# A change to a kernel

A Trainium2 kernel in raw Bass. Each change is traced through the code before it is run; then its result is given, and at the end why.

## The inputs

From the reference program:

~~~python
kernel_name = 'mk_dlrm_tower_d1_rec_r8_7016a3'
~~~

The reference program's inputs, by name, type and shape:

~~~text
dense_ctx: float32 [1024, 16]
ids: int32 [1024, 39]
tbl_0: float32 [1250, 16]
tbl_1: float32 [1000, 16]
tbl_2: float32 [12500, 16]
tbl_3: float32 [1250, 16]
tbl_4: float32 [125000, 16]
tbl_5: float32 [12500, 16]
tbl_6: float32 [1250, 16]
tbl_7: float32 [1250, 16]
tbl_8: float32 [1250, 16]
tbl_9: float32 [1250, 16]
tbl_10: float32 [1000, 16]
tbl_11: float32 [1250, 16]
tbl_12: float32 [1000, 16]
tbl_13: float32 [125000, 16]
tbl_14: float32 [1000, 16]
tbl_15: float32 [125000, 16]
tbl_16: float32 [1250, 16]
tbl_17: float32 [1250, 16]
tbl_18: float32 [12500, 16]
tbl_19: float32 [125000, 16]
tbl_20: float32 [12500, 16]
tbl_21: float32 [12500, 16]
tbl_22: float32 [1250, 16]
tbl_23: float32 [1000, 16]
tbl_24: float32 [1250, 16]
tbl_25: float32 [1000, 16]
tbl_26: float32 [1250, 16]
tbl_27: float32 [125000, 16]
tbl_28: float32 [12500, 16]
tbl_29: float32 [1000, 16]
tbl_30: float32 [1000, 16]
tbl_31: float32 [1000, 16]
tbl_32: float32 [12500, 16]
tbl_33: float32 [1250, 16]
tbl_34: float32 [1250, 16]
tbl_35: float32 [125000, 16]
tbl_36: float32 [125000, 16]
tbl_37: float32 [1250, 16]
tbl_38: float32 [1000, 16]
W_top1: float32 [272, 512]
b_top1: float32 [512]
W_top2: float32 [512, 256]
b_top2: float32 [256]
W_top3: float32 [256, 1]
L0_rec_w0: float32 [39, 39, 128]
L0_rec_w1: float32 [39, 64, 128]
L0_rec_w2: float32 [39, 64, 128]
L0_rec_b0: float32 [128]
L0_rec_b1: float32 [128]
L0_rec_b2: float32 [128]
~~~

## The kernel

This version passes the check below. Parts that the changes do not touch are left out, as marked.

~~~python
from contextlib import ExitStack
import concourse.bass as bass
from concourse import mybir
F32 = mybir.dt.float32
F32R = mybir.dt.float32r
I32 = mybir.dt.int32
ALU = mybir.AluOpType
ACT = mybir.ActivationFunctionType
AX_X = mybir.AxisListType.X
P = 128
FIELDS = 39
DIM = 16
BATCH = 1024
SIZE = 128
HALF = SIZE // 2
TILE = 512
SAMPLES = TILE // DIM
TILES = BATCH // SAMPLES
GROUPS = P // FIELDS
GP = GROUPS * FIELDS
SLOTS = -(-SAMPLES // GROUPS)
LAST_SLOTS = SAMPLES - (GROUPS - 1) * SLOTS
ROTATIONS = FIELDS // 2 + 1
C0 = -(-ROTATIONS // GROUPS)
C0_ROWS = [GP] * C0
C1 = -(-FIELDS // 2)
C1_ROWS = [P] * C1
MIDDLE = slice(P // 4, 3 * P // 4)
UNIT = 4
NATIVE, OWN, POOL, STACKED = range(4)
UNITS = {
# ... lines 32 to 37 left out
SPLIT = [3, 12, 8]
SPREAD = {"b": (0, 4), "a": (12, 16), "c": (8, 12), "d": (4, 8), "e": (16, C1)}
SLICE = {"1a": "b", "1b": "a", "1c": "c", "1d": "d", "1e": "e",
         "2a": "a", "2b": "b", "2c": "c", "2d": "d", "2e": "e"}
START, END = "start", "end"
FORMED = (["0a", "0b", "1a", "1b", "1c", "1d", "1e"],
          ["0a", "0b", "2b", "2a", "2c", "2d", "1a", "1b", "2e", "1c", "1d", "1e"],
          ["2b", "2a", "2d", "2c", "2e"])
HIGHS = (["0a", "1b", "1c", "1d", "1s"],
         ["0a", "2b", "2d", "1b", "2s", "1c", "1d", "1s"],
         ["2b", "2d", "2s"])
OWN_LOWS = (["0a", "1c", "1s"],
            ["0a", "2s", "1c", "1s"],
            ["2s"])
POOL_LOWS = (["1b", "1d"],
             ["2b", "2d", "1b", "1d"],
             ["2b", "2d"])
TAKEN = (["0b", "0a", "1a", "1b", "1c", "1e", "1d", "1s"],
         ["0b", "0a", "2a", "2c", "2b", "1a", "2d", "2e", "2s", "1b", "1c", "1e", "1d", "1s"],
         ["2a", "2c", "2b", "2d", "2e", "2s"])
RING = 4
POOL_RING = 2
def count(steps, t, unit=None, kinds=range(4), ago=0):
    start, turn, end = steps
    def of_kinds(units):
        return sum(UNITS[u][0] in kinds for u in units)
    def upto(units):
        return of_kinds(units[:units.index(unit) + 1]) if unit else 0
    if t is START:
        return upto(start)
    if t is END:
        return of_kinds(start) + of_kinds(turn) * (TILES - 1 - ago) + upto(turn if ago else end)
    return of_kinds(start) + upto(turn) - of_kinds(turn) * ago + t * of_kinds(turn)
def slot(t, unit):
    return (count(FORMED, t if t is START or t is END else 0, unit) - 1) % RING
assert len(FORMED[1]) % RING == 0
assert [UNITS[u][0] for u in FORMED[0][1 - RING:]] == [UNITS[u][0] for u in FORMED[1][1 - RING:]]
H1 = 512
H2 = 256
CTX = 16
TOP_LOADS = 11
M1 = H1 // P
M2 = H2 // P
BANK = 512
NH = BATCH // BANK
Z_COLS = (slice(0, BANK), slice(BANK, BATCH - SAMPLES), slice(BATCH - SAMPLES, BATCH))
def tower(nc, table, ids, offsets, ctx_t, w0a, w0b, w1, w2, b0, b1, b2, wt1, bt1, wt2, bt2, wt3, out):
    with ExitStack() as ctx:
        def sb(name, shape, dt=F32):
            return ctx.enter_context(nc.sbuf_tensor(name, shape, dt))
        def sem(name):
            return ctx.enter_context(nc.semaphore(name))
        x0_dram = nc.dram_tensor("x0_rows", [1 + TILES * 2 * FIELDS, TILE], F32, kind="Internal").ap()
        ids_sb = sb("ids_sb", [GP, TILES * SLOTS], I32)
        offsets_sb = sb("offsets_sb", [GP, SLOTS], I32)
        rows_sb = sb("rows_sb", [GP, SLOTS], I32)
        gathered = sb("gathered", [GP, SLOTS * DIM])
        leaving = sb("leaving", [GP, SLOTS * DIM])
        x0_rep = sb("x0_rep", [GP, TILE])
        prod = sb("prod", [P, RING, UNIT, TILE])
        own_hi = sb("own_hi", [P, UNIT, TILE], F32R)
        own_lo = sb("own_lo", [P, UNIT, TILE], F32R)
        pool_hi = sb("pool_hi", [P, POOL_RING, UNIT, TILE], F32R)
        pool_lo = sb("pool_lo", [P, POOL_RING, UNIT, TILE], F32R)
        stacked = sb("stacked", [P, TILE], F32R)
# ... lines 103 to 125 left out
        bt2_sb = sb("bt2_sb", [P, M2])
        def staged(slot, rows, chunks):
            return prod[0:rows, slot, :, :].rearrange("p u n -> p (u n)")[:, 0:chunks * SIZE].rearrange(
                "p (c s) -> p c s", s=SIZE)
        w1_staged, w2_staged, w0b_staged = staged(0, P, SPLIT[1]), staged(1, P, SPLIT[2]), staged(2, GP, C0)
        ws_staged = staged(3, P, 2)
        with ExitStack() as passing:
            x0_rot = passing.enter_context(
                nc.sbuf_tensor("x0_rot", [GP, C0, TILE], F32))
            x0_spread = passing.enter_context(
                nc.sbuf_tensor("x0_spread", [P, C1, TILE], F32))
# ... lines 137 to 150 left out
            "p (c n) -> p c n", c=M1) for x in (pool_hi, pool_lo))
        wt1c_hi = x0_rep[0:3 * CTX, :].bitcast(F32R)
        h2 = prod[:, 1, :, :].rearrange("p (m h) n -> p m h n", h=NH)
        y = prod[0:1, 0, 0:NH, :]
        ps = ctx.enter_context(nc.psum_tensor("ps", [P, 8, BANK], F32))
        ps0, ps1, ps2 = (ps[:, i, :] for i in range(3))
        rep_ps = ps[0:GP, 3, :]
        x1 = ps[:, 4, :]
        x2 = ps[:, 5, :]
        BANKS1 = ((6, 7, 3, 4), (0, 1, 5, 2))
        BANKS2 = ((6, 7), (3, 4))
        BANKS3 = (6, 3)
        ids_loaded = sem("ids_loaded")
        rows_ready = sem("rows_ready")
        rows_seen = sem("rows_seen")
        tile_gathered = sem("tile_gathered")
        leaving_ready = sem("leaving_ready")
        x0_written = sem("x0_written")
        rep_loaded = sem("rep_loaded")
        rep_ready = sem("rep_ready")
        rot_loaded = {unit: sem("rot_loaded_" + unit) for unit in ("0a", "0b")}
        spread_loaded = {letter: sem("spread_loaded_" + letter) for letter in SPREAD}
        w0_loaded = sem("w0_loaded")
        w0b_loaded = sem("w0b_loaded")
# ... lines 175 to 179 left out
        wlo_ready = sem("wlo_ready")
        biases_loaded = sem("biases_loaded")
        top_loaded = sem("top_loaded")
        prod_ready = sem("prod_ready")
        half_ready = sem("half_ready")
        hi_ready = sem("hi_ready")
        own_lo_ready = sem("own_lo_ready")
        pool_lo_ready = sem("pool_lo_ready")
        used = {NATIVE: sem("native_used"), OWN: sem("own_used"), POOL: sem("pool_used"),
                STACKED: sem("stacked_used")}
        x1_ready = sem("x1_ready")
        x2_ready = sem("x2_ready")
        direct0_ready = sem("direct0_ready")
# ... lines 193 to 207 left out
        out_written = sem("out_written")
        def x0_rows(t, first, pattern):
            return bass.AP(tensor=x0_dram.tensor, offset=t * (2 * FIELDS * TILE) + (TILE + first), ap=pattern)
        block = ctx.enter_context(nc.Block())
        @block.gpsimd
        def _(pool):
            def low_parts(t, unit):
                _, first, end = UNITS[unit]
                i = POOL_LOWS[0 if t is START else 1].index(unit) % POOL_RING
                pool.wait_ge(hi_ready, count(HIGHS, t, unit))
                nc.gpsimd.tensor_tensor(pool_lo[:, i, 0:end - first, :], prod[:, slot(t, unit), 0:end - first, :],
                                        pool_hi[:, i, 0:end - first, :].bitcast(F32), ALU.subtract
                                        ).then_inc(pool_lo_ready, 1)
            def look_up(t):
                nc.gpsimd.tensor_tensor(rows_sb[:], ids_sb[:, bass.ds(t * SLOTS, SLOTS)], offsets_sb[:],
                                        ALU.add).then_inc(rows_ready, 1)
                pool.wait_ge(rows_ready, t + 1)
                pool.sem_inc(rows_seen, 1)
            def gather(first, end):
                for j in range(first, end):
                    nc.gpsimd.indirect_dma_start(
                        gathered[:, DIM * j:DIM * (j + 1)], None, table[:, :],
                        bass.IndirectOffsetOnAxis(ap=rows_sb[:, j:j + 1], axis=0),
                    ).then_inc(tile_gathered, 16)
            pool.wait_ge(ids_loaded, 32)
            look_up(0)
            gather(0, SLOTS)
            pool.wait_ge(leaving_ready, 1)
            look_up(1)
            gather(0, SLOTS)
            low_parts(START, "1b")
            pool.wait_ge(leaving_ready, 2)
            look_up(2)
            gather(0, 2)
            low_parts(START, "1d")
            gather(2, SLOTS)
            with pool.Fori(0, TILES - 3) as t:
                low_parts(t, "2b")
                pool.wait_ge(leaving_ready, t + 3)
                look_up(t + 3)
                gather(0, 1)
                low_parts(t, "2d")
                low_parts(t, "1b")
                gather(1, 3)
                low_parts(t, "1d")
                gather(3, SLOTS)
            with pool.Fori(TILES - 3, TILES - 1) as t:
                for unit in POOL_LOWS[1]:
                    low_parts(t, unit)
            for unit in POOL_LOWS[2]:
                low_parts(END, unit)
        @block.sync
        def _(sp):
            sp.dma_start(ids_sb[:], ids).then_inc(ids_loaded, 16)
            sp.dma_start(offsets_sb[:], offsets).then_inc(ids_loaded, 16)
            sp.dma_start(w0_sb[:], w0a).then_inc(w0_loaded, 16)
            sp.dma_start(w0b_staged, w0b).then_inc(w0b_loaded, 16)
            for i, w, w_staged, w_sb, loaded in ((1, w1, w1_staged, w1_sb, w1_loaded),
                                                 (2, w2, w2_staged, w2_sb, w2_loaded)):
                whole = w[0:(C1 - 1) * P, :].rearrange("(c p) s -> p c s", p=P)
                sp.dma_start(w_staged, whole[:, 0:SPLIT[i], :]).then_inc(loaded, 16)
                sp.dma_start(w_sb[:, :, :], whole[:, SPLIT[i]:, :]).then_inc(loaded, 16)
                for g in range(2):
                    sp.dma_start(ws_staged[HALF * g:HALF * (g + 1), i - 1, :], w[(C1 - 1) * P:, :]
                                 ).then_inc(ws_loaded, 16)
            for b, b_sb in ((b0, b0_sb), (b1, b1_sb), (b2, b2_sb)):
                sp.dma_start(b_sb[:], b.rearrange("(s a) -> s a", a=1)).then_inc(biases_loaded, 16)
            def write_x0(tile):
                sp.wait_ge(leaving_ready, tile + 1)
                for r in reversed(range(GROUPS)):
                    n = DIM * (SLOTS if r < GROUPS - 1 else LAST_SLOTS)
                    sp.dma_start(x0_rows(tile, r * SLOTS * DIM, [[TILE, FIELDS], [FIELDS * TILE, 2], [1, n]]),
                                 leaving[FIELDS * r:FIELDS * (r + 1), 0:n].unsqueeze(1).to_broadcast([FIELDS, 2, n])
                                 ).then_inc(x0_written, 16)
            def load_rotations(t):
                sp.dma_start(x0_rep[:, :], x0_rows(t, 0, [[TILE, FIELDS], [0, GROUPS], [1, TILE]])
                             ).then_inc(rep_loaded, 16)
                for unit in ("0a", "0b"):
                    _, c, end = UNITS[unit]
                    sp.dma_start(x0_rot[:, c:end, :],
                                 x0_rows(t, c * TILE, [[TILE, FIELDS], [C0 * TILE, GROUPS], [1, (end - c) * TILE]])
                                 ).then_inc(rot_loaded[unit], 16)
            def load_spread(t, letter):
                c, end = SPREAD[letter]
                if end == C1:
                    end -= 1
                    sp.dma_start(x0_spread[:, end, :], x0_rows(t, end * TILE, [[0, P], [1, TILE]])
                                 ).then_inc(spread_loaded[letter], 16)
                for rows, field in ((MIDDLE, c), (slice(0, P // 4), C1 + c), (slice(3 * P // 4, P), C1 + c)):
                    sp.dma_start(x0_spread[rows, c:end, :],
                                 x0_rows(t, field * TILE, [[0, rows.stop - rows.start], [1, (end - c) * TILE]])
                                 ).then_inc(spread_loaded[letter], 16)
            def reload_spread(t, letter):
                sp.wait_ge(prod_ready, count(FORMED, t, "2" + letter))
                load_spread(t + 1, letter)
            def reload_rotations(t, turn, ahead):
                sp.wait_ge(prod_ready, count(FORMED, turn, "0b"))
                sp.wait_ge(x0_written, 16 * GROUPS * t + 16 * GROUPS * (ahead + 1))
                load_rotations(t + ahead)
            write_x0(0)
            sp.wait_ge(x0_written, 16 * GROUPS)
            load_rotations(0)
            for letter in SPREAD:
                load_spread(0, letter)
            write_x0(1)
            for i in range(3):
                sp.dma_start(ctx_sb[CTX * i:CTX * (i + 1)], ctx_t).then_inc(top_loaded, 16)
                sp.dma_start(wt1c_sb[CTX * i:CTX * (i + 1)], wt1[2 * P:, :]).then_inc(top_loaded, 16)
            for dst, src in ((wt1_sb[:], wt1[0:2 * P, :].rearrange("(c p) n -> p c n", p=P)),
                             (wt2_sb[:], wt2.rearrange("(c p) n -> p c n", p=P)),
                             (wt3_sb[:], wt3), (bt1_sb[:], bt1), (bt2_sb[:], bt2)):
                sp.dma_start(dst, src).then_inc(top_loaded, 16)
            reload_rotations(0, START, 1)
            def reload(t):
                for letter in "bacd":
                    reload_spread(t, letter)
                write_x0(t + 2)
                reload_spread(t, "e")
                reload_rotations(t, t, 2)
            with sp.Fori(0, TILES - 2) as t:
                reload(t)
            for letter in SPREAD:
                reload_spread(TILES - 2, letter)
            sp.wait_ge(y_ready, NH)
            sp.dma_start(out.rearrange("(h b) a -> a h b", h=NH), y).then_inc(out_written, 16)
            sp.wait_ge(out_written, 16)
        @block.vector
        def _(dve):
# ... lines 336 to 340 left out
            for i, (w, w_hi, w_lo) in enumerate(((w0_sb[:, 0:SPLIT[0], :], w0_hi, w0_lo),
                                                 (w1_staged, w1_hi, w1_lo), (w2_staged, w2_hi, w2_lo),
                                                 (ws_staged[0:HALF], ws_hi[0:HALF], ws_lo))):
                dve.wait_ge(whi_ready, i + 1)
                nc.vector.tensor_tensor(w_lo[:], w, w_hi[:].bitcast(F32), ALU.subtract).then_inc(wlo_ready, 1)
            dve.wait_ge(wlo_ready, 4)
            def products(t, unit, chunk_rows, left, right, half=None):
                units = FORMED[0] if t is START else FORMED[1] + FORMED[2 if t is END else 1]
                place = len(units) - 1 - units[::-1].index(unit) - RING
                if place >= 0:
                    holder = units[place]
                    ago = int(t is not START and place < len(FORMED[1]))
                    if UNITS[holder][0] == NATIVE:
                        dve.wait_ge(used[NATIVE], count(TAKEN, t, holder, [NATIVE], ago))
                    elif UNITS[holder][0] == OWN:
                        dve.wait_ge(own_lo_ready, count(OWN_LOWS, t, holder, ago=ago))
                    else:
                        dve.wait_ge(pool_lo_ready, count(POOL_LOWS, t, holder, ago=ago))
                    if holder[1] == "e":
                        dve.wait_ge(own_lo_ready, count(OWN_LOWS, t, holder[0] + "s", ago=ago))
                _, first, end = UNITS[unit]
                end += unit[1] == "e"
# ... lines 363 to 366 left out
                for c, m in parts:
                    if m:
                        rows = chunk_rows[c]
                        last = nc.vector.tensor_tensor(prod[0:rows, slot(t, unit), c - first:c - first + m, :],
                                                       left(rows, c, m), right(rows, c, m), ALU.mult)
                last.then_inc(half_ready if half == 0 else prod_ready, 1)
            def low_parts(t, unit, rows=P):
                _, first, end = UNITS[unit]
                dve.wait_ge(hi_ready, count(HIGHS, t, unit))
                nc.vector.tensor_tensor(own_lo[0:rows, 0:end - first, :], prod[0:rows, slot(t, unit), 0:end - first, :],
                                        own_hi[0:rows, 0:end - first, :].bitcast(F32), ALU.subtract
                                        ).then_inc(own_lo_ready, 1)
            def stacked_low_parts(t, unit):
                dve.wait_ge(hi_ready, count(HIGHS, t, unit))
                nc.vector.tensor_tensor(stacked[HALF:P, :], prod[HALF:P, slot(t, unit[0] + "e"), UNIT - 1, :],
                                        stacked[HALF:P, :].bitcast(F32), ALU.subtract).then_inc(own_lo_ready, 1)
            def same(x):
                return lambda rows, c, m: x[0:rows, :].unsqueeze(1).to_broadcast([rows, m, TILE])
            def chunks_of(x):
                return lambda rows, c, m: x[0:rows, c:c + m, :]
            def layer0(t, tile):
                dve.wait_ge(rep_ready, tile + 1)
                for unit in ("0a", "0b"):
                    dve.wait_ge(rot_loaded[unit], 16 * (tile + 1))
                    products(t, unit, C0_ROWS, chunks_of(x0_rot), same(rep_ps))
                low_parts(t, "0a", GP)
            def form(t, tile, unit, x, half=None):
                letter = SLICE[unit]
                if x is x1:
                    dve.wait_ge(spread_loaded[letter], (64 if letter == "e" else 48) * (tile + 1))
                shift = SPREAD[letter][0] - UNITS[unit][1]
                products(t, unit, C1_ROWS, lambda rows, c, m: x0_spread[0:rows, c + shift:c + shift + m, :],
                         same(x), half)
            def form_first(t, tile):
                form(t, tile, "2a", x2, half=0)
                form(t, tile, "2b", x2)
                form(t, tile, "2a", x2, half=1)
            def sum_dims(z_out, src):
                return nc.vector.tensor_reduce(z_out, src.rearrange("p (b d) -> p b d", d=DIM), AX_X, ALU.add)
            def sum01(t):
                dve.wait_ge(direct0_ready, t + 1)
                dve.wait_ge(direct1_ready, t + 1)
                sum_dims(z[:, 0, bass.ds(t * SAMPLES, SAMPLES)], direct01[:, :]).then_inc(sum01_done, 1)
            def sum2(t):
                dve.wait_ge(direct2_ready, t + 2)
                sum_dims(z[:, 1, bass.ds(t * SAMPLES, SAMPLES)], direct2[:, :]).then_inc(sum2_done, 1)
            layer0(START, 0)
            dve.wait_ge(x1_ready, 2)
# ... lines 415 to 439 left out
            def low(dst, src, hi):
                return nc.vector.tensor_tensor(dst, src, hi.bitcast(F32), ALU.subtract)
            def z_low_parts(i):
                cols = Z_COLS[i]
                dve.wait_ge(z_hi_ready, i + 1)
                low(z_lo[:, :, cols], z[:, :, cols], z_hi[:, :, cols]).then_inc(z_lo_ready, 1)
# ... lines 446 to 459 left out
            def h1_low_parts(n):
                for m in range(M1):
                    dve.wait_ge(h1_hi_ready, 2 * (M1 * n + m + 1))
                    low(h1_lo[n][:, m, :], h1[:, m, :], h1_hi[n][:, m, :]).then_inc(h1_lo_ready, 1)
# ... lines 464 to 474 left out
        def _(pe):
            LAYERS = ((C0_ROWS, w0_sb, 0, w0_hi, w0_lo, ps0),
                      (C1_ROWS, w1_sb, SPLIT[1], w1_hi, w1_lo, ps1),
                      (C1_ROWS, w2_sb, SPLIT[2], w2_hi, w2_lo, ps2))
            def contract(t, unit):
# ... lines 480 to 490 left out
                else:
                    pe.wait_ge(own_lo_ready, count(OWN_LOWS, t, unit))
                if kind == STACKED:
                    nc.tensor.matmul(out_ps, ws_hi[:, layer - 1, :], stacked[:, :], start=start, stop=False)
                    mm = nc.tensor.matmul(out_ps, ws_lo[:, layer - 1, :], stacked[0:HALF, :], start=False, stop=stop)
                    mm.then_inc(used[STACKED], 1)
                    return
                i = (count(POOL_LOWS, t if t is START or t is END else 0, unit) - 1) % POOL_RING if kind == POOL else 0
                for c in range(first, end):
                    rows = slice(0, chunk_rows[c])
                    begin, finish = start and c == first, stop and c == end - 1
                    if unit == "2a" and c == first + UNIT // 2:
                        pe.wait_ge(prod_ready, count(FORMED, t, unit))
                    if kind == NATIVE:
                        mm = nc.tensor.matmul(out_ps, w_native[rows, c - native_first, :],
                                              prod[rows, slot(t, unit), c - first, :], start=begin, stop=finish)
                    else:
# ... lines 508 to 511 left out
                        mm = nc.tensor.matmul(out_ps, w_hi[rows, c, :], hi, start=False, stop=finish)
                mm.then_inc(used[kind], 1)
            pe.wait_ge(w0_ready, 1)
            pe.wait_ge(wlo_ready, 4)
            pe.wait_ge(w1_loaded, 32)
            pe.wait_ge(w2_loaded, 32)
            def keep_busy(n):
                for _ in range(n):
                    nc.tensor.matmul(ps[:, 6, :], w0_sb[:, 0, :], w0_sb[:, 0:TILE // SIZE, :].rearrange(
                        "p c s -> p (c s)"), start=True, stop=True)
            pe.wait_ge(x0_written, 16 * GROUPS)
            keep_busy(9)
            for unit in TAKEN[0]:
                if unit == "1a":
                    keep_busy(4)
                elif unit == "1b":
                    keep_busy(5)
                contract(START, unit)
            with pe.Fori(0, TILES - 1) as t:
                for unit in TAKEN[1]:
                    if unit == "0b":
                        pe.wait_ge(direct0_ready, t + 1)
                    elif unit == "2a":
                        pe.wait_ge(direct2_ready, t + 1)
                    elif unit == "1a":
                        pe.wait_ge(direct1_ready, t + 1)
                    contract(t, unit)
            def mlp1(n):
                cols = slice(BANK * n, BANK * (n + 1))
                for m in range(M1):
                    outs = slice(P * m, P * (m + 1))
                    bank = ps[:, BANKS1[n][m], :]
                    for c in range(2):
                        nc.tensor.matmul(bank, wt1_hi[:, c, outs], z_lo[:, c, cols], start=(c == 0), stop=False)
                        nc.tensor.matmul(bank, wt1_lo[:, c, outs], z_hi[:, c, cols], start=False, stop=False)
                        nc.tensor.matmul(bank, wt1_hi[:, c, outs], z_hi[:, c, cols], start=False, stop=False)
                    nc.tensor.matmul(bank, wt1c_parts[:, outs], ctx_parts[:, cols],
                                     start=False, stop=True).then_inc(h1_done, 1)
            def mlp2(n):
                for m in range(M2):
                    outs = slice(P * m, P * (m + 1))
                    bank = ps[:, BANKS2[n][m], :]
                    for c in range(M1):
                        pe.wait_ge(h1_lo_ready, M1 * n + (M1 if n == 0 else c + 1))
                        nc.tensor.matmul(bank, wt2_hi[:, c, outs], h1_lo[n][:, c, :], start=(c == 0), stop=False)
                        nc.tensor.matmul(bank, wt2_lo[:, c, outs], h1_hi[n][:, c, :], start=False, stop=False)
                        mm = nc.tensor.matmul(bank, wt2_hi[:, c, outs], h1_hi[n][:, c, :],
                                              start=False, stop=(c == M1 - 1))
                    mm.then_inc(h2_done, 1)
            def mlp3(n):
                for c in range(M2):
                    pe.wait_ge(h2_ready, M2 * n + c + 1)
                    mm = nc.tensor.matmul(ps[0:1, BANKS3[n], :], wt3_sb[:, c:c + 1], h2[:, c, n, :],
                                          start=(c == 0), stop=(c == M2 - 1))
                mm.then_inc(y_done, 1)
            pe.wait_ge(z_lo_ready, 1)
            pe.wait_ge(top_lo_ready, 3)
            pe.wait_ge(top_hi_ready, 5)
            mlp1(0)
            pe.wait_ge(direct2_ready, TILES)
            for unit in TAKEN[2]:
                contract(END, unit)
            pe.wait_ge(top_lo_ready, 4)
            mlp2(0)
            pe.wait_ge(z_lo_ready, 3)
            mlp1(1)
            mlp3(0)
# ... lines 579 to 581 left out
        def _(act):
            def relu(dst, src, bias):
                return nc.scalar.activation(dst, src, ACT.Relu, bias=bias)
            def copy(dst, src):
                return nc.scalar.activation(dst, src, ACT.Copy)
            LOW, HIGH = slice(0, HALF), slice(HALF, SIZE)
            def high_parts(t, unit, rows=P):
                kind, first, end = UNITS[unit]
                formed = unit[0] + "e" if kind == STACKED else unit
                act.wait_ge(prod_ready, count(FORMED, t, formed))
                ring = POOL_RING if kind == POOL else 1
                n = count(TAKEN, t if t is START or t is END else 0, unit, [kind])
                if n > ring:
                    act.wait_ge(used[kind], count(TAKEN, t, unit, [kind]) - ring)
                if kind == STACKED:
                    dst, src = stacked[:, :], prod[:, slot(t, formed), UNIT - 1, :]
                else:
                    hi = own_hi if kind == OWN else pool_hi[:, (n - 1) % POOL_RING, :, :]
                    dst, src = hi[0:rows, 0:end - first, :], prod[0:rows, slot(t, unit), 0:end - first, :]
                copy(dst, src).then_inc(hi_ready, 1)
            def take_x0(tile, first=False):
                act.wait_ge(tile_gathered, 16 * SLOTS * (tile + 1))
                if not first:
                    act.wait_ge(x0_written, 16 * GROUPS * tile)
                copy(leaving[:], gathered[:]).then_inc(leaving_ready, 1)
            def copy_rep(tile):
                act.wait_ge(rep_loaded, 16 * (tile + 1))
                copy(rep_ps, x0_rep[:, :]).then_inc(rep_ready, 1)
            def next_factor(out_ps, bias, x, x_ready):
                for half in (LOW, HIGH):
                    relu(x[half, :], out_ps[LOW, :], bias[LOW, :]).then_inc(x_ready, 1)
            def direct_outputs(tile, out_ps, bias, direct, direct_ready):
                act.wait_ge(sum01_done, tile + 1)
                relu(direct, out_ps[HIGH, :], bias[HIGH, :]).then_inc(direct_ready, 1)
            def factor1(t):
                act.wait_ge(used[OWN], count(TAKEN, t, "0a", [OWN]))
                next_factor(ps0, b0_sb, x1, x1_ready)
            def direct0(tile):
                direct_outputs(tile, ps0, b0_sb, direct01[LOW, :], direct0_ready)
            def outputs1(t, tile):
                act.wait_ge(used[STACKED], count(TAKEN, t, None, [STACKED]))
                next_factor(ps1, b1_sb, x2, x2_ready)
                direct_outputs(tile, ps1, b1_sb, direct01[HIGH, :], direct1_ready)
            def outputs2(t, tile):
                act.wait_ge(used[STACKED], count(TAKEN, t, "2s", [STACKED]))
                act.wait_ge(sum2_done, tile + 1)
                relu(direct2[:, :], ps2, b2_sb[:, :]).then_inc(direct2_ready, 1)
            act.sem_inc(direct2_ready, 1)
            act.wait_ge(w0_ready, 1)
            copy(w0_hi[:], w0_sb[:, 0:SPLIT[0], :]).then_inc(whi_ready, 1)
            act.wait_ge(w1_loaded, 32)
            copy(w1_hi[:], w1_staged).then_inc(whi_ready, 1)
            act.wait_ge(w2_loaded, 32)
            copy(w2_hi[:], w2_staged).then_inc(whi_ready, 1)
            act.wait_ge(ws_loaded, 64)
            copy(ws_hi[:], ws_staged).then_inc(whi_ready, 1)
            act.wait_ge(biases_loaded, 16 * 3)
            take_x0(0, first=True)
            copy_rep(0)
            high_parts(START, "0a", GP)
            factor1(START)
            direct0(0)
            high_parts(START, "1b")
            take_x0(1)
            for unit in ("1c", "1d", "1s"):
                high_parts(START, unit)
            def turn(t, writes):
                copy_rep(t + 1)
                high_parts(t, "0a", GP)
                outputs1(t, t)
                high_parts(t, "2b")
                if writes:
                    take_x0(t + 2)
                factor1(t)
                high_parts(t, "2d")
                direct0(t + 1)
                high_parts(t, "1b")
                high_parts(t, "2s")
                high_parts(t, "1c")
                high_parts(t, "1d")
                outputs2(t, t)
                high_parts(t, "1s")
            with act.Fori(0, TILES - 2) as t:
                turn(t, True)
            turn(TILES - 2, False)
            act.wait_ge(top_loaded, 16 * TOP_LOADS)
            copy(wt1c_hi, wt1c_sb[:]).then_inc(top_hi_ready, 1)
            copy(ctx_parts[:, :], ctx_sb[:]).then_inc(top_hi_ready, 1)
            act.wait_ge(top_lo_ready, 1)
            for rows in (slice(0, CTX), slice(2 * CTX, 3 * CTX)):
                copy(wt1c_parts[rows, :], wt1c_hi[rows, :].bitcast(F32)).then_inc(top_hi_ready, 1)
            act.wait_ge(used[OWN], count(TAKEN, END, None, [OWN]))
            copy(wt1_hi, wt1_sb[:]).then_inc(top_hi_ready, 1)
            def z_high_parts(cols):
                copy(z_hi[:, :, cols], z[:, :, cols]).then_inc(z_hi_ready, 1)
            act.wait_ge(sum01_done, TILES)
            act.wait_ge(sum2_done, TILES)
            z_high_parts(Z_COLS[0])
            def h1_outputs(n, m):
                act.wait_ge(h1_done, M1 * n + m + 1)
                if n:
                    act.wait_ge(h1_lo_ready, M1)
                for dst in (h1, h1_hi[n]):
                    relu(dst[:, m, :], ps[:, BANKS1[n][m], :], bt1_sb[:, m:m + 1]).then_inc(h1_hi_ready, 1)
            def h2_outputs(n):
                for m in range(M2):
                    act.wait_ge(h2_done, M2 * n + m + 1)
                    relu(h2[:, m, n, :], ps[:, BANKS2[n][m], :], bt2_sb[:, m:m + 1]).then_inc(h2_ready, 1)
            outputs1(END, TILES - 1)
            z_high_parts(Z_COLS[1])
# ... lines 692 to 697 left out
            h1_outputs(0, 3)
            act.wait_ge(used[POOL], count(TAKEN, END, "2b", [POOL]))
            copy(wt2_hi, wt2_sb[:]).then_inc(top_hi_ready, 1)
            outputs2(END, TILES - 1)
            act.wait_ge(sum01_done, TILES + 1)
            act.wait_ge(sum2_done, TILES + 1)
            z_high_parts(Z_COLS[2])
            h2_outputs(0)
# ... lines 706 to 708 left out
def kernel(**inputs):
    import numpy as np
    import concourse.bacc as bacc
    from concourse.bass_utils import run_bass_kernel_spmd
    a = {k: np.asarray(v) for k, v in inputs.items()}
    tables = [a[f"tbl_{f}"] for f in range(FIELDS)]
    starts = np.cumsum([0] + [t.shape[0] for t in tables[:-1]]).astype(np.int32)
    sample = np.minimum(np.arange(GROUPS)[:, None] * SLOTS + np.arange(SLOTS)[None, :], SAMPLES - 1)
    ids = a["ids"].reshape(TILES, SAMPLES, FIELDS)[:, sample, :]
    ids = ids.transpose(1, 3, 0, 2).reshape(GP, TILES * SLOTS)
    offsets = np.broadcast_to(np.tile(starts, GROUPS)[:, None], (GP, SLOTS))
    i = np.arange(FIELDS)
    w0 = a["L0_rec_w0"]
    w0a = np.zeros((FIELDS, GROUPS, C0, SIZE), np.float32)
    w0b = np.zeros((FIELDS, GROUPS, C0, SIZE), np.float32)
    for r in range(ROTATIONS):
        k = (i + r) % FIELDS
# ... lines 726 to 732 left out
    def paired(w, layer):
        order = {w_c: SPREAD[SLICE[u]][0] + w_c - first for u, (_, first, end) in UNITS.items()
                 if u[0] == layer and u in SLICE for w_c in range(first, end)}
        chunks = w[fields, p[None, :] % HALF][[order[w_c] for w_c in range(C1 - 1)]]
        return np.concatenate([chunks.reshape((C1 - 1) * P, SIZE), w[C1 - 1]])
# ... lines 738 to 751 left out
    args = [nc.dram_tensor(k_, v.shape, mybir.dt.from_np(v.dtype), kind="ExternalInput").ap() for k_, v in host.items()]
    args.append(nc.dram_tensor("out", (BATCH, 1), F32, kind="ExternalOutput").ap())
# ... lines 754 to 757 left out
~~~

## The check

Each version is built for the chip and then run in the instruction-level simulator with its race detector on. The run must end, and the outputs must be finite and agree with the reference within bounds. A version can fail by a data race, a semaphore race, a deadlock, NaN or inf, wrong values, a read of memory that it has not written, or a refusal by the build. The simulator fills memory that was never written with NaN and refuses most reads of bytes that still belong to an earlier tile.

## Change 1, to the kernel above

~~~diff
--- before.py
+++ after.py
@@ -18,8 +18,8 @@
 TILES = BATCH // SAMPLES
 GROUPS = P // FIELDS
 GP = GROUPS * FIELDS
-SLOTS = -(-SAMPLES // GROUPS)
-LAST_SLOTS = SAMPLES - (GROUPS - 1) * SLOTS
+SLOTS = -(-FIELDS * SAMPLES // P)
+FULL = FIELDS * SAMPLES // SLOTS
 ROTATIONS = FIELDS // 2 + 1
 C0 = -(-ROTATIONS // GROUPS)
 C0_ROWS = [GP] * C0
@@ -76,6 +76,7 @@
 H2 = 256
 CTX = 16
 TOP_LOADS = 11
+WRITES = 3
 M1 = H1 // P
 M2 = H2 // P
 BANK = 512
@@ -88,11 +89,10 @@
         def sem(name):
             return ctx.enter_context(nc.semaphore(name))
         x0_dram = nc.dram_tensor("x0_rows", [1 + TILES * 2 * FIELDS, TILE], F32, kind="Internal").ap()
-        ids_sb = sb("ids_sb", [GP, TILES * SLOTS], I32)
-        offsets_sb = sb("offsets_sb", [GP, SLOTS], I32)
-        rows_sb = sb("rows_sb", [GP, SLOTS], I32)
-        gathered = sb("gathered", [GP, SLOTS * DIM])
-        leaving = sb("leaving", [GP, SLOTS * DIM])
+        ids_sb = sb("ids_sb", [P, TILES * SLOTS], I32)
+        offsets_sb = sb("offsets_sb", [P, SLOTS], I32)
+        rows_sb = sb("rows_sb", [P, 2, SLOTS], I32)
+        gathered = sb("gathered", [P, 2, SLOTS * DIM])
         x0_rep = sb("x0_rep", [GP, TILE])
         prod = sb("prod", [P, RING, UNIT, TILE])
         own_hi = sb("own_hi", [P, UNIT, TILE], F32R)
@@ -154,6 +154,7 @@
         y = prod[0:1, 0, 0:NH, :]
         ps = ctx.enter_context(nc.psum_tensor("ps", [P, 8, BANK], F32))
         ps0, ps1, ps2 = (ps[:, i, :] for i in range(3))
+        stacked_ps, stacked_ps_end = ps[HALF:P, 7, :], ps[HALF:P, 0, :]
         rep_ps = ps[0:GP, 3, :]
         x1 = ps[:, 4, :]
         x2 = ps[:, 5, :]
@@ -162,9 +163,7 @@
         BANKS3 = (6, 3)
         ids_loaded = sem("ids_loaded")
         rows_ready = sem("rows_ready")
-        rows_seen = sem("rows_seen")
         tile_gathered = sem("tile_gathered")
-        leaving_ready = sem("leaving_ready")
         x0_written = sem("x0_written")
         rep_loaded = sem("rep_loaded")
         rep_ready = sem("rep_ready")
@@ -183,6 +182,7 @@
         prod_ready = sem("prod_ready")
         half_ready = sem("half_ready")
         hi_ready = sem("hi_ready")
+        stacked_hi_ready = sem("stacked_hi_ready")
         own_lo_ready = sem("own_lo_ready")
         pool_lo_ready = sem("pool_lo_ready")
         used = {NATIVE: sem("native_used"), OWN: sem("own_used"), POOL: sem("pool_used"),
@@ -214,43 +214,55 @@
             def low_parts(t, unit):
                 _, first, end = UNITS[unit]
                 i = POOL_LOWS[0 if t is START else 1].index(unit) % POOL_RING
-                pool.wait_ge(hi_ready, count(HIGHS, t, unit))
+                pool.wait_ge(hi_ready, count(HIGHS, t, unit, (OWN, POOL)))
                 nc.gpsimd.tensor_tensor(pool_lo[:, i, 0:end - first, :], prod[:, slot(t, unit), 0:end - first, :],
                                         pool_hi[:, i, 0:end - first, :].bitcast(F32), ALU.subtract
                                         ).then_inc(pool_lo_ready, 1)
-            def look_up(t):
-                nc.gpsimd.tensor_tensor(rows_sb[:], ids_sb[:, bass.ds(t * SLOTS, SLOTS)], offsets_sb[:],
+            def look_up(tile, half):
+                nc.gpsimd.tensor_tensor(rows_sb[:, half, :], ids_sb[:, bass.ds(tile * SLOTS, SLOTS)], offsets_sb[:],
                                         ALU.add).then_inc(rows_ready, 1)
-                pool.wait_ge(rows_ready, t + 1)
-                pool.sem_inc(rows_seen, 1)
-            def gather(first, end):
+            def gather(tile, half, first, end):
+                pool.wait_ge(rows_ready, tile + 1)
                 for j in range(first, end):
                     nc.gpsimd.indirect_dma_start(
-                        gathered[:, DIM * j:DIM * (j + 1)], None, table[:, :],
-                        bass.IndirectOffsetOnAxis(ap=rows_sb[:, j:j + 1], axis=0),
+                        gathered[:, half, DIM * j:DIM * (j + 1)], None, table[:, :],
+                        bass.IndirectOffsetOnAxis(ap=rows_sb[:, half, j:j + 1], axis=0),
                     ).then_inc(tile_gathered, 16)
+            def rows_free(tile):
+                pool.wait_ge(x0_written, 16 * WRITES * (tile - 1))
+            EARLY, MIDWAY = 7, 9
             pool.wait_ge(ids_loaded, 32)
-            look_up(0)
-            gather(0, SLOTS)
-            pool.wait_ge(leaving_ready, 1)
-            look_up(1)
-            gather(0, SLOTS)
+            for tile in range(2):
+                look_up(tile, tile)
+                gather(tile, tile, 0, SLOTS)
+            rows_free(2)
+            look_up(2, 0)
             low_parts(START, "1b")
-            pool.wait_ge(leaving_ready, 2)
-            look_up(2)
-            gather(0, 2)
+            gather(2, 0, 0, SLOTS)
+            rows_free(3)
+            look_up(3, 1)
             low_parts(START, "1d")
-            gather(2, SLOTS)
-            with pool.Fori(0, TILES - 3) as t:
+            gather(3, 1, 0, EARLY)
+            def turn(t, half):
                 low_parts(t, "2b")
-                pool.wait_ge(leaving_ready, t + 3)
-                look_up(t + 3)
-                gather(0, 1)
+                gather(t + 3, 1 - half, EARLY, MIDWAY)
                 low_parts(t, "2d")
                 low_parts(t, "1b")
-                gather(1, 3)
+                gather(t + 3, 1 - half, MIDWAY, SLOTS)
+                rows_free(t + 4)
+                look_up(t + 4, half)
                 low_parts(t, "1d")
-                gather(3, SLOTS)
+                gather(t + 4, half, 0, EARLY)
+            with pool.Fori(0, (TILES - 4) // 2) as pair:
+                for half in range(2):
+                    turn(pair * 2 + half, half)
+            with pool.Fori(TILES - 4, TILES - 3) as t:
+                low_parts(t, "2b")
+                gather(t + 3, 1, EARLY, MIDWAY)
+                low_parts(t, "2d")
+                low_parts(t, "1b")
+                gather(t + 3, 1, MIDWAY, SLOTS)
+                low_parts(t, "1d")
             with pool.Fori(TILES - 3, TILES - 1) as t:
                 for unit in POOL_LOWS[1]:
                     low_parts(t, unit)
@@ -272,13 +284,16 @@
                                  ).then_inc(ws_loaded, 16)
             for b, b_sb in ((b0, b0_sb), (b1, b1_sb), (b2, b2_sb)):
                 sp.dma_start(b_sb[:], b.rearrange("(s a) -> s a", a=1)).then_inc(biases_loaded, 16)
-            def write_x0(tile):
-                sp.wait_ge(leaving_ready, tile + 1)
-                for r in reversed(range(GROUPS)):
-                    n = DIM * (SLOTS if r < GROUPS - 1 else LAST_SLOTS)
-                    sp.dma_start(x0_rows(tile, r * SLOTS * DIM, [[TILE, FIELDS], [FIELDS * TILE, 2], [1, n]]),
-                                 leaving[FIELDS * r:FIELDS * (r + 1), 0:n].unsqueeze(1).to_broadcast([FIELDS, 2, n])
-                                 ).then_inc(x0_written, 16)
+            def write_x0(tile, half):
+                sp.wait_ge(tile_gathered, 16 * SLOTS * (tile + 1))
+                n = SLOTS * DIM
+                sp.dma_start(x0_rows(tile, 0, [[n, HALF], [FIELDS * TILE, 2], [1, n]]),
+                             gathered[0:HALF, half, :].unsqueeze(1).to_broadcast([HALF, 2, n])).then_inc(x0_written, 16)
+                sp.dma_start(x0_rows(tile, HALF * n, [[n, FULL - HALF], [1, n]]), gathered[HALF:FULL, half, :]
+                             ).then_inc(x0_written, 16)
+                rest = FIELDS * TILE - FULL * n
+                sp.dma_start(x0_rows(tile, FULL * n, [[rest, 1], [1, rest]]), gathered[FULL:FULL + 1, half, 0:rest]
+                             ).then_inc(x0_written, 16)
             def load_rotations(t):
                 sp.dma_start(x0_rep[:, :], x0_rows(t, 0, [[TILE, FIELDS], [0, GROUPS], [1, TILE]])
                              ).then_inc(rep_loaded, 16)
@@ -302,14 +317,14 @@
                 load_spread(t + 1, letter)
             def reload_rotations(t, turn, ahead):
                 sp.wait_ge(prod_ready, count(FORMED, turn, "0b"))
-                sp.wait_ge(x0_written, 16 * GROUPS * t + 16 * GROUPS * (ahead + 1))
+                sp.wait_ge(x0_written, 16 * WRITES * (t + ahead + 1))
                 load_rotations(t + ahead)
-            write_x0(0)
-            sp.wait_ge(x0_written, 16 * GROUPS)
+            write_x0(0, 0)
+            sp.wait_ge(x0_written, 16 * WRITES)
             load_rotations(0)
             for letter in SPREAD:
                 load_spread(0, letter)
-            write_x0(1)
+            write_x0(1, 1)
             for i in range(3):
                 sp.dma_start(ctx_sb[CTX * i:CTX * (i + 1)], ctx_t).then_inc(top_loaded, 16)
                 sp.dma_start(wt1c_sb[CTX * i:CTX * (i + 1)], wt1[2 * P:, :]).then_inc(top_loaded, 16)
@@ -318,14 +333,14 @@
                              (wt3_sb[:], wt3), (bt1_sb[:], bt1), (bt2_sb[:], bt2)):
                 sp.dma_start(dst, src).then_inc(top_loaded, 16)
             reload_rotations(0, START, 1)
-            def reload(t):
-                for letter in "bacd":
+            def reload(t, half):
+                write_x0(t + 2, half)
+                for letter in SPREAD:
                     reload_spread(t, letter)
-                write_x0(t + 2)
-                reload_spread(t, "e")
                 reload_rotations(t, t, 2)
-            with sp.Fori(0, TILES - 2) as t:
-                reload(t)
+            with sp.Fori(0, (TILES - 2) // 2) as pair:
+                for half in range(2):
+                    reload(pair * 2 + half, half)
             for letter in SPREAD:
                 reload_spread(TILES - 2, letter)
             sp.wait_ge(y_ready, NH)
@@ -372,14 +387,15 @@
                 last.then_inc(half_ready if half == 0 else prod_ready, 1)
             def low_parts(t, unit, rows=P):
                 _, first, end = UNITS[unit]
-                dve.wait_ge(hi_ready, count(HIGHS, t, unit))
+                dve.wait_ge(hi_ready, count(HIGHS, t, unit, (OWN, POOL)))
                 nc.vector.tensor_tensor(own_lo[0:rows, 0:end - first, :], prod[0:rows, slot(t, unit), 0:end - first, :],
                                         own_hi[0:rows, 0:end - first, :].bitcast(F32), ALU.subtract
                                         ).then_inc(own_lo_ready, 1)
             def stacked_low_parts(t, unit):
-                dve.wait_ge(hi_ready, count(HIGHS, t, unit))
+                dve.wait_ge(stacked_hi_ready, 2 * count(HIGHS, t, unit, (STACKED,)))
                 nc.vector.tensor_tensor(stacked[HALF:P, :], prod[HALF:P, slot(t, unit[0] + "e"), UNIT - 1, :],
-                                        stacked[HALF:P, :].bitcast(F32), ALU.subtract).then_inc(own_lo_ready, 1)
+                                        stacked_ps_end if t is END else stacked_ps, ALU.subtract
+                                        ).then_inc(own_lo_ready, 1)
             def same(x):
                 return lambda rows, c, m: x[0:rows, :].unsqueeze(1).to_broadcast([rows, m, TILE])
             def chunks_of(x):
@@ -519,7 +535,7 @@
                 for _ in range(n):
                     nc.tensor.matmul(ps[:, 6, :], w0_sb[:, 0, :], w0_sb[:, 0:TILE // SIZE, :].rearrange(
                         "p c s -> p (c s)"), start=True, stop=True)
-            pe.wait_ge(x0_written, 16 * GROUPS)
+            pe.wait_ge(x0_written, 16 * WRITES)
             keep_busy(9)
             for unit in TAKEN[0]:
                 if unit == "1a":
@@ -594,16 +610,14 @@
                 if n > ring:
                     act.wait_ge(used[kind], count(TAKEN, t, unit, [kind]) - ring)
                 if kind == STACKED:
-                    dst, src = stacked[:, :], prod[:, slot(t, formed), UNIT - 1, :]
-                else:
-                    hi = own_hi if kind == OWN else pool_hi[:, (n - 1) % POOL_RING, :, :]
-                    dst, src = hi[0:rows, 0:end - first, :], prod[0:rows, slot(t, unit), 0:end - first, :]
+                    src = prod[:, slot(t, formed), UNIT - 1, :]
+                    copy((stacked_ps_end if t is END else stacked_ps).bitcast(F32R), src[HALF:P, :]
+                         ).then_inc(stacked_hi_ready, 1)
+                    copy(stacked[0:HALF, :], src[0:HALF, :]).then_inc(stacked_hi_ready, 1)
+                    return
+                hi = own_hi if kind == OWN else pool_hi[:, (n - 1) % POOL_RING, :, :]
+                dst, src = hi[0:rows, 0:end - first, :], prod[0:rows, slot(t, unit), 0:end - first, :]
                 copy(dst, src).then_inc(hi_ready, 1)
-            def take_x0(tile, first=False):
-                act.wait_ge(tile_gathered, 16 * SLOTS * (tile + 1))
-                if not first:
-                    act.wait_ge(x0_written, 16 * GROUPS * tile)
-                copy(leaving[:], gathered[:]).then_inc(leaving_ready, 1)
             def copy_rep(tile):
                 act.wait_ge(rep_loaded, 16 * (tile + 1))
                 copy(rep_ps, x0_rep[:, :]).then_inc(rep_ready, 1)
@@ -636,22 +650,18 @@
             act.wait_ge(ws_loaded, 64)
             copy(ws_hi[:], ws_staged).then_inc(whi_ready, 1)
             act.wait_ge(biases_loaded, 16 * 3)
-            take_x0(0, first=True)
             copy_rep(0)
             high_parts(START, "0a", GP)
             factor1(START)
             direct0(0)
             high_parts(START, "1b")
-            take_x0(1)
             for unit in ("1c", "1d", "1s"):
                 high_parts(START, unit)
-            def turn(t, writes):
+            def turn(t):
                 copy_rep(t + 1)
                 high_parts(t, "0a", GP)
                 outputs1(t, t)
                 high_parts(t, "2b")
-                if writes:
-                    take_x0(t + 2)
                 factor1(t)
                 high_parts(t, "2d")
                 direct0(t + 1)
@@ -661,9 +671,8 @@
                 high_parts(t, "1d")
                 outputs2(t, t)
                 high_parts(t, "1s")
-            with act.Fori(0, TILES - 2) as t:
-                turn(t, True)
-            turn(TILES - 2, False)
+            with act.Fori(0, TILES - 1) as t:
+                turn(t)
             act.wait_ge(top_loaded, 16 * TOP_LOADS)
             copy(wt1c_hi, wt1c_sb[:]).then_inc(top_hi_ready, 1)
             copy(ctx_parts[:, :], ctx_sb[:]).then_inc(top_hi_ready, 1)
@@ -713,10 +722,10 @@
     a = {k: np.asarray(v) for k, v in inputs.items()}
     tables = [a[f"tbl_{f}"] for f in range(FIELDS)]
     starts = np.cumsum([0] + [t.shape[0] for t in tables[:-1]]).astype(np.int32)
-    sample = np.minimum(np.arange(GROUPS)[:, None] * SLOTS + np.arange(SLOTS)[None, :], SAMPLES - 1)
-    ids = a["ids"].reshape(TILES, SAMPLES, FIELDS)[:, sample, :]
-    ids = ids.transpose(1, 3, 0, 2).reshape(GP, TILES * SLOTS)
-    offsets = np.broadcast_to(np.tile(starts, GROUPS)[:, None], (GP, SLOTS))
+    place = np.minimum(np.arange(P * SLOTS), FIELDS * SAMPLES - 1)
+    ids = a["ids"].reshape(TILES, SAMPLES, FIELDS).transpose(0, 2, 1).reshape(TILES, FIELDS * SAMPLES)
+    ids = ids[:, place].reshape(TILES, P, SLOTS).transpose(1, 0, 2).reshape(P, TILES * SLOTS)
+    offsets = starts[place // SAMPLES].reshape(P, SLOTS)
     i = np.arange(FIELDS)
     w0 = a["L0_rec_w0"]
     w0a = np.zeros((FIELDS, GROUPS, C0, SIZE), np.float32)
~~~

### Trace

1. The hunks, in order.
- Constants: `SLOTS` is now ceil(39·32/128) = 10. `LAST_SLOTS` goes and `FULL` = 1248 // 10 = 124 comes. `WRITES` = 3.
- Buffers: `ids_sb` and `offsets_sb` take 128 partitions; `rows_sb` and `gathered` take two halves; `leaving` goes.
- PSUM: `stacked_ps` is bank 7 and `stacked_ps_end` bank 0, both on partitions 64-127.
- Semaphores: `rows_seen` and `leaving_ready` go; `stacked_hi_ready` comes.
- Pool: new `look_up`, `gather`, `rows_free` and turn schedule. `low_parts` counts only OWN and POOL highs.
- SP: new `write_x0`, with the writes moved to the top of `reload`, and pairs of turns.
- DVE: the stacked low part reads PSUM.
- PE: the wait uses `WRITES`.
- ACT: the stacked copy is split in two; `take_x0` goes; one loop covers TILES-1 turns.
- Host: ids and offsets are laid out flat, field-major.

2. Layout. Partition p, slot j holds flat place 10p+j, field = place // 32, and its 16 floats belong at place·16 = field·512 + sample·16. Writing partition p at p·160 matches that. `rest` = 19968 − 124·160 = 128 floats, which is 8 slots, places 1240 to 1247. `place` is clamped to 1247, so partitions 125-127 gather legal rows. The values and bounds are right.

3. Are enough doubled rows written? Only partitions 0-63 are written twice: 64·160 = 10240 floats = 20 fields, so rows 39-58 exist. Rotations read row i + c + 7g, at most 38 + 6 + 14 = 58. Spread reads reach C1 + 18 = 38, plus row 19 alone. Row 58 is the last read and the last written.

4. Halves and trips. Pool pairs run t = 0..27. At t=0, half 0: `gather(3, 1, 7, 9)`, `gather(3, 1, 9, 10)`, then `look_up(4, 0)` and `gather(4, 0, 0, 7)`. At t=27, half 1: tile 30 in half 0 is finished and tile 31 in half 1 gets slots 0-6. The single trip t=28 finishes tile 31. SP pairs run t = 0..29 and write tiles 2..31 with half = t % 2 = tile % 2. All tiles are covered and the halves agree.

5. Can it hang? `write_x0(2, 0)` at the top of `reload(0)` needs `tile_gathered` ≥ 480. Tile 2 is gathered after START "1b", which needs no tile beyond tile 0, and `rows_free(2)` needs 48 from `write_x0(0, 0)`. `rows_free(4)` in turn 0 needs 144, given by `write_x0(2, 0)`. Tile 3 completes after turn 0's "1b", whose tile 1 spread is loaded by `reload(0)`, and SP wants tile 3 only in `reload(1)`. No cycle.

6. `x0_written`. Before `write_x0(1, 1)`, SP waits for 48. Before `write_x0(2, 0)`, `reload_rotations(0, START, 1)` waits for 96. Before tile t+2's write, the previous turn's `reload_rotations` waited for 48·(t+2). So when a tile's writes start, all earlier ones have landed, and the thresholds 48·(tile−1) in `rows_free` each have one meaning.

7. Stacked path. ACT copies to PSUM partitions 64-127 with a 4-byte dtype, then to `stacked[0:HALF]`, each adding 1. DVE waits for 2·count, so both are done. Its operands are one SBUF and one PSUM input, all starting at partition 64. PE's `contract` takes `own_lo_ready`, which follows both copies. Before the next stacked copy ACT waits on `used[STACKED]`, which follows PE, which follows the DVE read. `contract` is partly left out; the printed wait is enough here.

8. Do banks 7 and 0 meet another user? `mlp1(0)` writes bank 7 after the last loop `contract` of "1s", which waits for its DVE read. The END stacked copy therefore uses bank 0: ps0's last reads are ACT's `direct0(TILES - 1)`, and ACT's wait for `used[OWN]` after the loop covers them, since the last "1c" it counts follows ACT's later copy of "1c". `mlp1(1)` writes bank 0 only after `contract(END, "2s")`. `direct01` and `direct2` are declared in left-out lines; `direct01` stays live while `mlp1(0)` fills banks 6 and 7, so a place there would already conflict for it. No printed conflict.

9. `hi_ready` now rises only for OWN and POOL units. Both `low_parts` count with `(OWN, POOL)`, and `stacked_low_parts` uses the new semaphore. The printed counts agree.

10. The removed blocks carried waits. Formerly tile 1's gathers followed `pool.wait_ge(leaving_ready, 1)`, and `leaving_ready` rose after ACT's `wait_ge(tile_gathered, 16 * SLOTS * (tile + 1))`. No gather of tile k+1 was therefore in flight while tile k's count was being awaited. Does something else now give that separation?

11. Start, by hand. `for tile in range(2): look_up(tile, tile); gather(tile, tile, 0, SLOTS)`. The only wait inside `gather` is `rows_ready >= tile + 1`. Pool issues 10 indirect DMAs for tile 0, then `look_up(1, 1)`, then 10 more for tile 1. All 20 add 16 to the one `tile_gathered`, and up to 320 can arrive. SP waits in `write_x0(0, 0)` for `tile_gathered` ≥ 160. Nothing between Pool's two batches waits for 160.

12. Can tile 1's increments fill that 160? The Trainium skill's DMA page on why a DMA increments by 16 says each participating engine adds its +1 independently, and that two DMAs in flight sharing one semaphore can let the wait for the first pass early, with stale data seen. It asks for one semaphore per in-flight slot. One SDMA engine may finish tile 1 shares while another still owes tile 0 shares. The same queue is no answer: nothing orders DMAs across the 16 engines. SP could then read `gathered[.., 0, ..]` before tile 0 is complete.

13. Is it only the start? In turn t the last gather of tile t+3 is issued, then `rows_free(t + 4)` waits for 48·(t+3), meaning tile t+2 written. It says nothing of tile t+3's gathers. Then `gather(t + 4, half, 0, EARLY)` adds up to 112 more. SP's threshold for tile t+3, 160·(t+4), can be met with tile t+4's increments. At t=0 the threshold is 640, and tile 4's seven DMAs can contribute. The ambiguity recurs every turn.

14. Reuse of `rows_sb` half 0 by `look_up(2, 0)` rests on `x0_written` ≥ 48, itself resting on the ambiguous 160. That is a consequence, not a separate fault. Space: `ids_sb` drops from 1408 to 1280 bytes per partition, and `gathered` at 1280 replaces two buffers of 704, so there is no growth.

15. Weighing. Layout, halves, progress and the PSUM staging close. What does not close is `tile_gathered`: two tiles' DMAs are in flight on one semaphore with an intermediate threshold, first at SP's wait for 160. The program structure makes this possible on every run and it is met at the first `write_x0`. The data race on `gathered` follows from it. The forecast is a semaphore race; the doubt is whether the detector takes one software queue's DMAs as completing in order.

Verdict before the run: it fails with a semaphore race (chance of passing: 27 in 100).

### Result

The version failed with a semaphore race.

~~~text
SemaphoreRace: SP (I-392) waits for semaphore $102 tile_gathered >= 160, which can be met by Pool (I-57) (incremented it to 16), Pool (I-60) (incremented it to 32), Pool (I-63) (incremented it to 48), Pool (I-66) (incremented it to 64), Pool (I-69) (incremented it to 80), Pool (I-72) (incremented it to 96), Pool (I-75) (incremented it to 112), Pool (I-78) (incremented it to 128), Pool (I-81) (incremented it to 144), Pool (I-84) (incremented it to 160) and also by Pool (I-89) (incremented it to 176), Pool (I-92) (incremented it to 192), Pool (I-95) (incremented it to 208), Pool (I-98) (incremented it to 224), Pool (I-101) (incremented it to 240), Pool (I-104) (incremented it to 256), Pool (I-107) (incremented it to 272), Pool (I-110) (incremented it to 288), Pool (I-113) (incremented it to 304), Pool (I-116) (incremented it to 320): on hardware the wait may pass after either.
~~~

## Trying a fix

Steps 11 to 13 found this fault: SP's wait for `tile_gathered` >= 160 can be met by tile 0's increments (Pool I-57 to I-84) or tile 1's (I-89 to I-116). Each half gets its own semaphore; `rows_free` already orders same-half gathers.

~~~diff
--- before.py
+++ after.py
@@ -164,5 +164,5 @@
         ids_loaded = sem("ids_loaded")
         rows_ready = sem("rows_ready")
-        tile_gathered = sem("tile_gathered")
+        tile_gathered = [sem("tile_gathered_0"), sem("tile_gathered_1")]
         x0_written = sem("x0_written")
         rep_loaded = sem("rep_loaded")
@@ -228,5 +228,5 @@
                         gathered[:, half, DIM * j:DIM * (j + 1)], None, table[:, :],
                         bass.IndirectOffsetOnAxis(ap=rows_sb[:, half, j:j + 1], axis=0),
-                    ).then_inc(tile_gathered, 16)
+                    ).then_inc(tile_gathered[half], 16)
             def rows_free(tile):
                 pool.wait_ge(x0_written, 16 * WRITES * (tile - 1))
@@ -286,5 +286,5 @@
                 sp.dma_start(b_sb[:], b.rearrange("(s a) -> s a", a=1)).then_inc(biases_loaded, 16)
             def write_x0(tile, half):
-                sp.wait_ge(tile_gathered, 16 * SLOTS * (tile + 1))
+                sp.wait_ge(tile_gathered[half], 8 * SLOTS * (tile + 2 - half))
                 n = SLOTS * DIM
                 sp.dma_start(x0_rows(tile, 0, [[n, HALF], [FIELDS * TILE, 2], [1, n]]),
~~~

Per half, the thresholds are 160, 320 and so on for tiles 0, 2, 4 and 1, 3, 5. Tile k+2 is gathered only after `x0_written` shows tile k written, which follows SP's wait for tile k, so no uncounted increment can come early. The net semaphore count against the original kernel rises by none. The remaining risk is a fault this race hid, most likely in the stacked PSUM path or its left-out neighbours; passing is likelier. Chance of passing: 80 in 100.

The patched version passed the check.

The run confirms the cause and the patch, which was not run on a chip. It cures the fault: each half's threshold now has one meaning. It adds no wait, and the gathers of the two tiles may still be in flight together, so it gives up no overlap and no part of the change. The printed code shows no other place to mend. The pass covers the three patched hunks together.

## Why change 1 failed

The rule comes from the Trainium skill's DMA page: DMA engines finish independently, so two DMAs in flight that share a semaphore can let the first one's wait pass early, with stale data seen on trn2. Before the change, Pool's `leaving_ready` waits kept the batches apart. On a chip SP could therefore write out incomplete rows; the failing version was not run on one.

The trace in hindsight. The forecast was right, and steps 10 to 12 decided it. Step 13's later cases, such as 640 with increments from tile 4, follow from the code, but the check stopped at the first wait, so they were not run. Steps 7 and 8 touched left-out lines of `contract` and the direct-output declarations; the patched version leaves the PSUM staging alone and passes, which supports both steps. Step 15's doubt is settled for this wait: the checker does not take the increments of one software queue's DMAs on one semaphore as landing in order.

To carry over. When a change double-buffers DMA loads and removes the wait between batches, check whether a threshold meant for one batch can be filled by the next on the same semaphore; if it can, give each in-flight slot its own, or keep the next batch's DMAs ordered after the wait or after the increments that it counts.
